# A change to a kernel

A Trainium2 kernel in Tile for eight cores. Each change is traced through the code before it is run; then its result is given, and at the end why.

## The inputs

From the reference program:

~~~python
kernel_name = 'mk_seq_preln_d2_jaxref_r8_714adf'
~~~

The reference program's inputs, by name, type and shape, before any split over the cores:

~~~text
L0_attn_x: bfloat16 [8, 512, 128]
L0_attn_w_in: bfloat16 [128, 128]
L0_attn_log_lambda: bfloat16 [128]
L0_attn_w_out: bfloat16 [128, 128]
L0_attn_D_skip: bfloat16 [128]
L0_attn_ln1_g: bfloat16 [128]
L0_attn_ln1_b: bfloat16 [128]
L0_attn_ln2_g: bfloat16 [128]
L0_attn_ln2_b: bfloat16 [128]
L0_attn_w1: bfloat16 [256, 128]
L0_attn_b1: bfloat16 [256]
L0_attn_w2: bfloat16 [128, 256]
L0_attn_b2: bfloat16 [128]
L0_ffn_router_w: bfloat16 [8, 128]
L0_ffn_w1: bfloat16 [8, 256, 128]
L0_ffn_w2: bfloat16 [8, 128, 256]
L1_attn_Wq: bfloat16 [128, 128]
L1_attn_Wk: bfloat16 [128, 128]
L1_attn_Wv: bfloat16 [128, 128]
L1_attn_Wo: bfloat16 [128, 128]
L1_ffn_gate_w: bfloat16 [128, 8]
L1_ffn_bias: bfloat16 [8]
L1_ffn_up_w: bfloat16 [8, 128, 512]
L1_ffn_up_b: bfloat16 [8, 512]
L1_ffn_down_w: bfloat16 [8, 512, 128]
L1_ffn_down_b: bfloat16 [8, 128]
L1_ffn_sw_up: bfloat16 [128, 512]
L1_ffn_sb_up: bfloat16 [512]
L1_ffn_sw_down: bfloat16 [512, 128]
L1_ffn_sb_down: bfloat16 [128]
~~~

## The kernel

This version passes the check below. Parts that the changes do not touch are left out, as marked.

~~~python
import concourse.bass as bass
from concourse import mybir
from concourse.replica_groups import get_cc_xor_peer_info
F32 = mybir.dt.float32
BF = mybir.dt.bfloat16
I32 = mybir.dt.int32
U32 = mybir.dt.uint32
AF = mybir.ActivationFunctionType
OP = mybir.AluOpType
AX = mybir.AxisListType
PSUM = bass.MemoryType.PSUM
EPS = 1e-5
LNEXP = "natural_log_exp_and_others"
GELU = "gelu_and_others"
def input_shard_spec():
    return {"L0_attn_x": (("core_a", "core_b", "hbm"), None, None)}
def kernel(tc, ins, outs):
    body(tc, ins, outs)
def body(tc, ins, outs):
    nc = tc.nc
    out = outs[0]
    ENG = mybir.EngineType
    md = tc.manual_schedule(engines={ENG.Activation, ENG.SP, ENG.PE, ENG.DVE})
    md.__enter__()
    mc = tc.manual_schedule(engines={ENG.Pool})
    mc.__enter__()
    T = 512
    NT = 4
    with (
        tc.tile_pool(name="const", bufs=1) as cp,
        tc.tile_pool(name="act", bufs=1) as ap,
        tc.tile_pool(name="work", bufs=2) as wp,
    ):
        x_nat = cp.tile([128, NT, 128], BF, name="x_nat")
        wa = cp.tile([128, 6, 128], BF, name="wa")
        fw1T = cp.tile([128, 1, 2048], BF, name="fw1T")
        fw2T = cp.tile([128, 2, 1024], BF, name="fw2T")
        upw = cp.tile([128, 9, 512], BF, name="upw")
        dww = cp.tile([128, 9, 4, 128], BF, name="dww")
        nc.sync.dma_start(x_nat[:], ins["L0_attn_x"][:].rearrange("b (n p) d -> p (b n) d", p=128))
        nc.scalar.dma_start(wa[:, 0, :], ins["L0_attn_w_in"][:])
        nc.sync.dma_start(wa[:, 1, :], ins["L0_attn_w_out"][:])
        nc.sync.dma_start(wa[:, 2:4, :], ins["L0_attn_w1"][:].rearrange("(c p) d -> p c d", p=128))
        nc.sync.dma_start(wa[:, 4:6, :], ins["L0_attn_w2"][:].rearrange("p (c d) -> p c d", c=2))
        wq4 = cp.tile([128, 4, 128], BF, name="wq4")
        for i, nme in enumerate(["L1_attn_Wq", "L1_attn_Wk", "L1_attn_Wv", "L1_attn_Wo"]):
            nc.sync.dma_start(wq4[:, i, :], ins[nme][:])
        nc.sync.dma_start_transpose(fw1T[:], ins["L0_ffn_w1"][:].rearrange("e f d -> (e f) d"))
        nc.sync.dma_start_transpose(fw2T[:], ins["L0_ffn_w2"][:].rearrange("e h f -> (e h) f"))
        nc.sync.dma_start(upw[:, 8, :], ins["L1_ffn_sw_up"][:])
        ubc = cp.tile([128, 9, 512], BF, name="ubc")
        nc.sync.dma_start(ubc[:, 8, :], ins["L1_ffn_sw_up"][:][0:1, :].to_broadcast([128, 512]))
        nc.sync.dma_start(ubc[:, 0:8, :], ins["L1_ffn_up_w"][:][:, 0:1, :].rearrange("e h i -> h e i").to_broadcast([128, 8, 512]))
        nc.sync.dma_start(dww[:, 8, :, :], ins["L1_ffn_sw_down"][:].rearrange("(c p) h -> p c h", p=128))
        nc.sync.dma_start(upw[:, 0:8, :], ins["L1_ffn_up_w"][:].rearrange("e h i -> h e i"))
        nc.sync.dma_start(dww[:, 0:8, :, :].rearrange("p e c h -> p (e c) h"), ins["L1_ffn_down_w"][:].rearrange("e (c p) h -> p (e c) h", p=128))
        vca = cp.tile([128, 4], BF, name="vca")
        vcb = cp.tile([128, 4], BF, name="vcb")
        def col(eng, tl, i, nme, w=1):
            eng.dma_start(tl[:, i:i + w], ins[nme][:].rearrange("(w d) -> d w", w=w), allow_slow_non_contiguous=True)
        col(nc.scalar, vca, 0, "L0_attn_ln1_g")
        col(nc.scalar, vca, 1, "L0_attn_ln1_b")
        nc.scalar.preload_act_table_set(LNEXP)
        eps1 = cp.tile([128, 1], F32, name="eps1")
        nc.vector.memset(eps1[:], EPS)
        eps2 = cp.tile([128, 1], F32, name="eps2")
        nc.vector.memset(eps2[:], EPS * EPS / (1 + EPS))
        pri = cp.tile([1, 8], F32, name="pri")
        for e in range(8):
            nc.vector.memset(pri[:, e:e + 1], e / 16)
        wz = cp.tile([128, 128], BF, name="wz")
        nc.vector.memset(wz[:], 0.0)
        ident = cp.tile([128, 128], BF, name="ident")
        nc.gpsimd.memset(ident[:], 0.0)
        nc.gpsimd.affine_select(ident[:], ident[:], [[-1, 128]], OP.not_equal, 1.0, base=0, channel_multiplier=1)
        col(nc.gpsimd, vca, 2, "L0_attn_log_lambda")
        col(nc.gpsimd, vca, 3, "L0_attn_D_skip")
        col(nc.gpsimd, vcb, 0, "L0_attn_ln2_g")
        col(nc.gpsimd, vcb, 1, "L0_attn_ln2_b")
        lmn = cp.tile([128, 2], F32, name="lmn")
        nc.gpsimd.tensor_scalar(lmn[:, 0:1], vca[:, 2:3], 0.0, None, OP.min)
        nc.gpsimd.tensor_scalar(lmn[:, 1:2], vca[:, 2:3], -1.0, 0.0, OP.mult, OP.min)
        col(nc.gpsimd, vcb, 2, "L0_attn_b1", 2)
        b2r = cp.tile([1, 128], BF, name="b2r")
        nc.gpsimd.dma_start(b2r[:], ins["L0_attn_b2"][:].rearrange("(o d) -> o d", o=1))
        ones = cp.tile([1, 128], BF, name="ones")
        nc.vector.memset(ones[:], 1.0)
        vrow = cp.tile([8, 128], BF, name="vrow")
        nc.gpsimd.dma_start(vrow[:], ins["L0_ffn_router_w"][:])
        gw = cp.tile([128, 8], BF, name="gw")
        nc.gpsimd.dma_start(gw[:], ins["L1_ffn_gate_w"][:])
        gwb = cp.tile([128, 8], BF, name="gwb")
        nc.gpsimd.dma_start(gwb[:], ins["L1_ffn_gate_w"][:][0:1, :].to_broadcast([128, 8]))
        gbias = cp.tile([1, 8], BF, name="gbias")
        nc.gpsimd.dma_start(gbias[:], ins["L1_ffn_bias"][:].rearrange("(o d) -> o d", o=1))
        dbias = cp.tile([9, 128], BF, name="dbias")
        nc.gpsimd.dma_start(dbias[0:8, :], ins["L1_ffn_down_b"][:])
        nc.gpsimd.dma_start(dbias[8:9, :], ins["L1_ffn_sb_down"][:].rearrange("(o d) -> o d", o=1))
        cmask = cp.tile([128, 128], BF, name="cmask")
        nc.gpsimd.memset(cmask[:], 0.0)
        nc.gpsimd.affine_select(cmask[:], cmask[:], [[-1, 128]], OP.is_ge, -1e30, base=0, channel_multiplier=1)
        VA = ap.tile([128, NT, 16, 9], BF, name="VA")
        nc.gpsimd.memset(VA[:], 1.0)
        gm = cp.tile([128, 4], BF, name="gm")
        nc.gpsimd.memset(gm[:], 0.0)
        for g in range(4):
            nc.gpsimd.memset(gm[32 * g:32 * g + 32, g:g + 1], 1.0)
        nhalf = cp.tile([128, 1], F32, name="nhalf")
        nc.gpsimd.memset(nhalf[:], -0.5)
        vc = cp.tile([128, 8], F32, name="vc")
        g1, b1l, lgl, Dsk, g2 = (vc[:, i:i + 1] for i in range(5))
        def stats(srcs, nme):
            n = len(srcs)
            st = wp.tile([128, n, 6], F32, name="st_" + nme)
            mv = wp.tile([128, n, 2], F32, name="mv_" + nme)
            for i, s in enumerate(srcs):
                nc.vector.bn_stats(st[:, i, :], s)
                nc.vector.bn_aggr(mv[:, i, :], st[:, i, :])
            return mv
        def rstd(mv, n, nme, eps=None):
            r = wp.tile([128, n], F32, name="r_" + nme)
            nc.scalar.activation(r[:], mv[:, :, 1], AF.Ln, bias=(eps or eps1)[:])
            nc.scalar.activation(r[:], r[:], AF.Exp, scale=-0.5)
            return r
        def norm(dst, src, mv, r, i, eng=None):
            (eng or nc.vector).tensor_scalar(dst, src, mv[:, i, 0:1], r[:, i:i + 1], OP.subtract, OP.mult)
        rwT = cp.tile([128, 8], BF, name="rwT")
        wqT = cp.tile([128, 4, 128], BF, name="wqT")
        wkm = cp.tile([128, 4, 128], BF, name="wkm")
        nc.gpsimd.memset(wkm[:], 0.0)
        z1T = ap.tile([128, T], BF, name="z1T")
        acc = ap.tile([128, NT, 128], F32, name="acc")
        waT = cp.tile([128, 6, 128], BF, name="waT")
        with tc.tile_pool(name="psA", bufs=1, space=PSUM) as pa:
            def pt(shape=None, dt=F32):
                return pa.tile(shape or [128, 512], dt, name="pa", tag="pa", bufs=4)
            wt2 = pa.tile([128, 1024], BF, name="wt2")
            wmt = pa.tile([128, 512], F32, name="wm")
            def fl(n):
                for _ in range(n):
                    nc.tensor.matmul(wmt[:, 0:128], wz[:], wz[:], start=True, stop=True, skip_group_check=True)
            H = (0, 1)
            zr = ap.tile([128, NT, 128], BF, name="zr")
            z0 = ap.tile([128, NT, 128], BF, name="z0")
            st0 = wp.tile([128, NT, 6], F32, name="st0")
            mv0 = wp.tile([128, NT, 2], F32, name="mv0")
            r2 = wp.tile([128, NT], F32, name="r2")
            r1 = wp.tile([128, NT], F32, name="r1")
            g1p = cp.tile([128, 1], F32, name="g1p")
            dgD = cp.tile([128, 128], BF, name="dgD")
            nmr = cp.tile([128, NT], F32, name="nmr")
            lsum = cp.tile([128, 1], F32, name="lsum")
            lam2 = cp.tile([128, 2], F32, name="lam2")
            woT = cp.tile([128, 128], BF, name="woT")
            w1g = cp.tile([128, 2, 128], BF, name="w1g")
            b1p = cp.tile([128, 2], F32, name="b1p")
            fl(24)
            wt1 = pt([128, 1024], BF)
            nc.tensor.transpose(wt1[:, 0:128], wa[:, 0, :], ident[:])
            nc.tensor.transpose(wt1[:, 128:256], wa[:, 1, :], ident[:])
            for h in H:
                for t in (2 * h, 2 * h + 1):
# ... lines 163 to 165 left out
                hs = slice(2 * h, 2 * h + 2)
                nc.scalar.activation(r2[:, hs], mv0[:, hs, 1], AF.Ln, bias=eps2[:])
                if h == 0:
                    nc.scalar.activation(lmn[:], lmn[:], AF.Exp)
                nc.scalar.activation(r2[:, hs], r2[:, hs], AF.Exp, scale=-0.5)
            nc.scalar.activation(r1[:], mv0[:, :, 1], AF.Ln, bias=eps1[:])
            nc.scalar.activation(r1[:], r1[:], AF.Exp, scale=-0.5)
            nc.vector.tensor_copy(vc[:, 0:4], vca[:])
            nc.vector.tensor_scalar(g1p[:], vca[:, 0:1], float((1 + EPS) ** -0.5), None, OP.mult)
            nc.vector.tensor_add(lsum[:], lmn[:, 0:1], lmn[:, 1:2])
            zps = []
            fl(6)
            for i in range(2):
                nc.tensor.transpose(wt2[:, i * 128:(i + 1) * 128], wa[:, 2 + i, :], ident[:])
            fl(2)
            for h in H:
                zp = pt([128, 1024], BF)
                for i in range(2):
# ... lines 184 to 187 left out
                    if t == 1:
                        nc.vector.tensor_scalar(lam2[:], lmn[:], lsum[:], None, OP.mult)
                    nc.tensor.transpose(zp[:, i * 128:(i + 1) * 128], zr[:, t, :], ident[:])
                    fl(1)
                zps.append(zp)
            nc.vector.tensor_copy(waT[:, 0, :], wt1[:, 0:128])
            nc.vector.scalar_tensor_tensor(nmr[:], mv0[:, :, 0], -1.0, r1[:], OP.mult, OP.mult)
            nc.vector.tensor_scalar(woT[:], wt1[:, 128:256], lam2[:, 1:2], None, OP.mult)
            nc.vector.tensor_scalar(dgD[:], ident[:], Dsk, None, OP.mult)
            us = []
            for h in H:
                u = ap.tile([128, 256], BF, name="u%d" % h)
                nc.scalar.activation(u[:], zps[h][:, 0:256], AF.Identity, bias=b1l, scale=g1p[:])
                us.append(u)
            hps = [pa.tile([128, 4, 128], F32, name="hp", tag="hp", bufs=2) for _ in H]
            ys = []
            prev = 0.0
            for h in H:
                up = pt()
                nc.tensor.matmul(up[:, 0:256], waT[:, 0, :], us[h][:], start=True, stop=True)
                y = ap.tile([128, 256], BF, name="ys%d" % h)
                nc.vector.tensor_tensor_scan(y[:], lam2[:, 0:1].to_broadcast([128, 256]), up[:, 0:256], prev, OP.mult, OP.add)
                prev = y[:, 255:256]
                ys.append(y)
                if h == 0:
                    fl(2)
                    for i in range(2, 4):
                        nc.tensor.transpose(wt2[:, i * 128:(i + 1) * 128], wa[:, 2 + i, :], ident[:])
            for t in range(NT):
                nc.scalar.activation(z0[:, t, :], x_nat[:, t, :], AF.Identity, bias=nmr[:, t:t + 1], scale=r1[:, t:t + 1])
            for i in range(4):
                nc.tensor.transpose(wt2[:, (4 + i) * 128:(5 + i) * 128], wq4[:, i, :], ident[:])
            nc.scalar.copy(waT[:, 2:6, :].rearrange("p a b -> p (a b)"), wt2[:, 0:512])
            fl(4)
            mvh = [wp.tile([128, 2, 2], F32, name="mvh%d" % h) for h in H]
            sth = [wp.tile([128, 2, 6], F32, name="sth%d" % h) for h in H]
            rh = [wp.tile([128, 2], F32, name="rh%d" % h) for h in H]
            for h in H:
                hp = hps[h]
                for i in range(2):
                    sl = slice(i * 128, (i + 1) * 128)
                    nc.tensor.matmul(hp[:, i, :], us[h][:, sl], dgD[:], start=i == 0, stop=False, skip_group_check=True)
                nc.tensor.matmul(hp[:, 0:2, :], ident[:], z0[:, 2 * h:2 * h + 2, :], start=False, stop=False, skip_group_check=True)
                if h == 0:
                    fl(2)
                for i in range(2):
                    sl = slice(i * 128, (i + 1) * 128)
                    nc.tensor.matmul(hp[:, i, :], ys[h][:, sl], woT[:], start=False, stop=True, skip_group_check=True)
                for i in range(2):
                    nc.vector.bn_stats(sth[h][:, i, :], hp[:, i, :])
                for i in range(2):
                    nc.vector.bn_aggr(mvh[h][:, i, :], sth[h][:, i, :])
                nc.scalar.activation(rh[h][:], mvh[h][:, :, 1], AF.Ln, bias=eps1[:])
                nc.scalar.activation(rh[h][:], rh[h][:], AF.Exp, scale=-0.5)
            psb = pt()
            for c in range(2):
                nc.tensor.matmul(psb[:, c:c + 1], waT[:, 2 + c, :], vcb[:, 1:2], start=True, stop=True)
            rps = pt([128, 1024], BF)
            nc.tensor.transpose(rps[:, 0:8], vrow[:], ident[0:8, 0:8])
            nc.scalar.copy(wqT[:].rearrange("p a b -> p (a b)"), wt2[:, 512:1024])
            nc.scalar.copy(rwT[:], rps[:, 0:8])
            nc.vector.tensor_copy(vc[:, 4:8], vcb[:])
            nc.vector.tensor_scalar(w1g[:], waT[:, 2:4, :], g2, None, OP.mult)
            for j in range(4):
                nc.gpsimd.tensor_copy(wkm[:, j, :].rearrange("p (g j d) -> p g j d", g=4, j=4)[:, :, j, :],
# ... lines 253 to 256 left out
            for h in H:
                h2 = ap.tile([128, 2, 128], BF, name="h2%d" % h)
                hq = pt([128, 1024], BF)
                for i in range(2):
                    norm(h2[:, i, :], hps[h][:, i, :], mvh[h], rh[h], i)
                    nc.tensor.transpose(hq[:, i * 128:(i + 1) * 128], h2[:, i, :], ident[:])
                    fl(2)
                nc.tensor.matmul(hps[h][:, 0:2, :], ident[:], x_nat[:, 2 * h:2 * h + 2, :], start=False, stop=False, skip_group_check=True)
                nc.tensor.matmul(hps[h][:, 0:2, :], ones[:], b2r[:].unsqueeze(1).to_broadcast([1, 2, 128]), start=False, stop=False, skip_group_check=True)
                h2T = ap.tile([128, 256], BF, name="h2T%d" % h)
# ... lines 267 to 269 left out
            for h in H:
                hid = [ap.tile([128, 256], BF, name="hid%d%d" % (h, c)) for c in range(2)]
# ... lines 272 to 281 left out
            for h in H:
# ... lines 283 to 285 left out
                stz = wp.tile([128, 2, 6], F32, name="stz%d" % h)
                mv = wp.tile([128, 2, 2], F32, name="mvz%d" % h)
# ... lines 288 to 296 left out
            for h in H:
                z1 = ap.tile([128, 2, 128], BF, name="z1%d" % h)
# ... lines 299 to 310 left out
        def stats_mv(h, nme):
            return (wp.tile([128, 2, 6], F32, name="st_%s%d" % (nme, h)), wp.tile([128, 2, 2], F32, name="mv_%s%d" % (nme, h)))
        with tc.tile_pool(name="psB", bufs=1, space=PSUM, reuse_waits="tile") as pb:
            def p2():
                return pb.tile([128, 2, 512], F32, name="p2", tag="p2", bufs=3)
            def p1(dt=F32):
                return pb.tile([128, 512] if dt == F32 else [128, 1024], dt, name="p1", tag="p1", bufs=2)
            hps, yps = [], {}
            def b_up(e):
                hp = p2()
                for h in range(2) if e == 0 else ():
                    for c in range(2):
                        nc.tensor.matmul(hp[:, c, h * 256:(h + 1) * 256], fw1T[:, 0, c * 128:(c + 1) * 128], z1T[:, h * 256:(h + 1) * 256],
                                         start=True, stop=True)
                for c in range(2) if e else ():
                    nc.tensor.matmul(hp[:, c, :], fw1T[:, 0, e * 256 + c * 128:e * 256 + (c + 1) * 128], z1T[:], start=True, stop=True)
                hps.append(hp)
            def b_down(e):
                ha = wp.tile([128, 2, T], BF, name="ha", bufs=3)
                nc.scalar.activation(ha[:], hps[e][:], AF.Gelu)
                yp = p1()
                for t in range(NT):
                    for c in range(2):
                        nc.tensor.matmul(yp[:, t * 128:(t + 1) * 128], ha[:, c, t * 128:(t + 1) * 128],
                                         fw2T[:, c, e * 128:(e + 1) * 128], start=c == 0, stop=c == 1)
                yps[e] = yp
            def b_add(e, ts):
                for t in ts:
                    nc.vector.scalar_tensor_tensor(acc[:, t, :], yps[e][:, t * 128:(t + 1) * 128], gate[:, t, e:e + 1], acc[:, t, :], OP.mult, OP.add)
# ... lines 340 to 343 left out
            lg = ap.tile([128, NT, 8], F32, name="lg")
            nc.vector.tensor_copy(lg[:].rearrange("p a b -> p (a b)"), lgp[:, 0:32])
            b_up(1)
            mx = ap.tile([128, NT, 8], F32, name="mx")
            for t in range(NT):
                nc.vector.max(mx[:, t, :], lg[:, t, :])
            m12 = ap.tile([128, NT], F32, name="m12")
            nc.vector.tensor_add(m12[:], mx[:, :, 0], mx[:, :, 1])
            mk = ap.tile([128, NT, 8], F32, name="mk")
            nc.vector.tensor_tensor(mk[:], lg[:], mx[:, :, 1:2].to_broadcast([128, NT, 8]), OP.is_ge)
            dl = ap.tile([128, NT, 8], F32, name="dl")
            nc.vector.scalar_tensor_tensor(dl[:], m12[:].unsqueeze(2).to_broadcast([128, NT, 8]), -0.5, lg[:], OP.mult, OP.add)
            tg = ap.tile([128, NT, 8], F32, name="tg")
            gate = ap.tile([128, NT, 8], F32, name="gate")
# ... lines 358 to 368 left out
            def statc(h):
                st, mv = stats_mv(h, "c")
                for i in range(2):
                    nc.vector.bn_stats(st[:, i, :], acc[:, 2 * h + i, :])
                for i in range(2):
                    nc.vector.bn_aggr(mv[:, i, :], st[:, i, :])
                mvs.append(mv)
            wb = p2()
            for _ in range(8):
                nc.tensor.matmul(wb[:, 0, :], ident[:], z1T[:], start=True, stop=True, skip_group_check=True)
            b_add(6, (0, 1))
            b_add(7, (0, 1))
# ... lines 381 to 383 left out
            z2n = [ap.tile([128, 128], BF, name="z2n%d" % t) for t in range(NT)]
# ... lines 385 to 388 left out
        x3 = ap.tile([128, NT, 128], F32, name="x3")
        z3h = [ap.tile([128, 256], BF, name="z3h%d" % h) for h in range(2)]
        evd = [nc.dram_tensor("evd%d" % h, [7, 2, 128, 128], BF) for h in range(2)]
        zts = [ap.tile([128, 128], BF, name="zts%d" % t) for t in range(NT)]
        for t in range(NT):
            nc.gpsimd.memset(zts[t][:, 0:1], 1.0)
        gwd = cp.tile([128, 8], F32, name="gwd")
        gwh = cp.tile([128, 8], BF, name="gwh")
        gwl = cp.tile([128, 8], BF, name="gwl")
# ... lines 398 to 406 left out
        with tc.tile_pool(name="psM", bufs=1, space=PSUM, reuse_waits="tile") as pmm:
            def pm(dt=F32):
                return pmm.tile([128, 512] if dt == F32 else [128, 1024], dt, name="pm", tag="pm", bufs=1)
            def po():
                return pmm.tile([128, 512], F32, name="po", tag="po", bufs=1)
            psS = tc.tile_pool(name="psS", bufs=1, space=PSUM, reuse_waits="tile")
            pc = psS.__enter__()
            def psu():
                return pc.tile([128, 2, 512], F32, name="psu", tag="psu", bufs=3)
            AC, VC = nc.scalar.copy, nc.vector.tensor_copy
            z2h = [ap.tile([128, 256], BF, name="z2h%d" % h) for h in range(2)]
            QT = [ap.tile([128, 256], BF, name="QT%d" % h) for h in range(2)]
            KT = ap.tile([128, 4, T], BF, name="KT")
            def z2T(h, eng):
                zp = pm(BF)
                for i in range(2):
                    nc.tensor.transpose(zp[:, i * 128:(i + 1) * 128], z2n[2 * h + i][:], ident[:])
                eng(z2h[h][:], zp[:, 0:256])
            def q_mm(h, dst):
                nc.tensor.matmul(dst, wqT[:, 0, :], z2h[h][:], start=True, stop=True)
            def k_mm(h, a, dst):
                for i in range(2):
                    nc.tensor.matmul(dst[:, i * 256:(i + 1) * 256], wkm[:, 2 * a + i, :], z2h[h][:], start=True, stop=True)
            def v_mm(h, dst):
                for i in range(2):
                    nc.tensor.matmul(dst[:, i * 128:(i + 1) * 128], z2h[h][:, i * 128:(i + 1) * 128], wqT[:, 2, :], start=True, stop=True)
            def q_cp(h, src):
                nc.vector.tensor_scalar(QT[h][:], src, float(8 ** -0.5), None, OP.mult)
            def k_cp(h, a, src, eng):
                eng(KT[:, 2 * a:2 * a + 2, h * 256:(h + 1) * 256], src.rearrange("p (i w) -> p i w", i=2))
            def v_cp(h, src, eng):
                eng(VA[:, 2 * h:2 * h + 2, :, 0:8], src.rearrange("p (t h d) -> p t h d", t=2, h=16))
            QM = {t: ap.tile([128, 4, 128], BF, name="QM%d" % t) for t in range(NT)}
            def q_mask(t):
                nc.gpsimd.tensor_tensor(QM[t][:], QT[t // 2][:, (t % 2) * 128:(t % 2 + 1) * 128].unsqueeze(1).to_broadcast([128, 4, 128]),
                                        gm[:].unsqueeze(2).to_broadcast([128, 4, 128]), OP.mult)
            z2T(0, AC)
            ka, kb, k1, s0 = pm(), psu(), psu(), psu()[:, 0, :]
            qp = po()
            for _ in range(3):
                nc.tensor.matmul(s0, ident[:], z1T[:], start=True, stop=True, skip_group_check=True)
            q_mm(0, qp[:, 0:256])
            nc.tensor.matmul(ka[:, 0:256], wkm[:, 0, :], z2h[0][:], start=True, stop=True)
            nc.tensor.matmul(kb[:, 0, 0:256], wkm[:, 1, :], z2h[0][:], start=True, stop=True)
            k_mm(0, 1, k1[:, 0, :])
            q_cp(0, qp[:, 0:256])
            nc.scalar.copy(KT[:, 0, 0:256], ka[:, 0:256])
            nc.vector.tensor_copy(KT[:, 1, 0:256], kb[:, 0, 0:256])
            vp = po()
            v_mm(0, vp[:, 0:256])
            nc.tensor.matmul(s0, ident[:], z1T[:], start=True, stop=True, skip_group_check=True)
            s1 = psu()[:, 0, :]
            q_mask(1)
            rs.append(rstd(mvs[1], 2, "c1"))
            k_cp(0, 1, k1[:, 0, :], AC)
            v_cp(0, vp[:, 0:256], AC)
            for t in (2, 3):
                norm(z2n[t][:], acc[:, t, :], mvs[1], rs[1], t - 2)
            pts = {}
            sk = [0]
            hooks = {}
            tl = {}
            def units(qt):
                W = (qt + 1) * 128
                hpb = 512 // W
                nb = 4 // hpb
                nm = wp.tile([128, 16], F32, name="nm")
                nm0 = wp.tile([128, 16], F32, name="nm0", bufs=1)
                P = wp.tile([128, 16, W], BF, name="P%d" % qt, bufs=1)
                PT = wp.tile([128, 16 * (qt + 1), 128], BF, name="PT%d" % qt, bufs=1)
                pts[qt] = PT
                for b in range(nb):
                    n4 = 4 * hpb
                    for a in range(2):
                        if qt == 2:
                            for g in range(2):
                                gg = 2 * a + g
                                p = b * 4 + gg
                                sv = ps1()[:, 0:W]
                                nc.tensor.matmul(sv, QM[qt][:, gg, :], KT[:, b, 0:W], start=True, stop=False, skip_group_check=True)
                                nc.tensor.matmul(sv[:, W - 128:W], ident[:], cmask[:], start=False, stop=True, skip_group_check=True)
                                nc.vector.tensor_reduce(nm[:, p:p + 1], sv, AX.X, OP.max, negate=True)
                                nc.scalar.activation(P[:, p, :], sv, AF.Exp, bias=nm[:, p:p + 1])
                            after(qt, b, a, P, PT, n4)
                            continue
                        first = sk[0] == 0
                        if first:
                            svs = [u.rearrange("p (i w) -> p i w", w=W) for u in (s0, s1)]
                        else:
                            sv = psu()[:, :, 0:hpb * W].rearrange("p g (i w) -> p g i w", w=W)
                            svs = [sv[:, g] for g in range(2)]
                        for g in range(2):
                            gg = 2 * a + g
                            gs = slice(32 * gg, 32 * gg + 32)
                            for i in range(hpb):
                                if first:
                                    nc.tensor.matmul(svs[g][:, i, :], QT[0][gs, 128:256], KT[gs, b * hpb + i, 0:W],
                                                     start=i == 0, stop=False, skip_group_check=True, tile_position=(32 * gg, 0))
                                else:
                                    nc.tensor.matmul(svs[g][:, i, :], QM[qt][:, gg, :], KT[:, b * hpb + i, 0:W], start=i == 0, stop=False, skip_group_check=True)
                            nc.tensor.matmul(svs[g][:, :, W - 128:W], ident[:], cmask[:].unsqueeze(1).to_broadcast([128, hpb, 128]),
                                             start=False, stop=True, skip_group_check=True)
                        p0 = (b * 4 + 2 * a) * hpb
                        if not first:
                            nc.vector.tensor_reduce(nm[:, p0:p0 + 2 * hpb].rearrange("p (g i) -> p g i", g=2), sv, AX.X, OP.max, negate=True)
                        for g in range(2):
                            nmx = nm0 if first and g else nm
                            if first:
                                nc.vector.tensor_reduce(nmx[:, g * hpb:(g + 1) * hpb], svs[g], AX.X, OP.max, negate=True)
                            for i in range(hpb):
                                p = p0 + g * hpb + i
                                nc.scalar.activation(P[:, p, :], svs[g][:, i, :], AF.Exp, bias=nmx[:, p:p + 1])
                        after(qt, b, a, P, PT, n4)
            def after(qt, b, a, P, PT, n4):
                if a == 1:
                    nc.sync.dma_start_transpose(PT[:, b * n4 * (qt + 1):(b + 1) * n4 * (qt + 1), :],
                                                P[:, b * n4:(b + 1) * n4, :].rearrange("p h w -> p (h w)"))
                for hk in hooks.get(sk[0], []):
                    hk()
                sk[0] += 1
            def warm(tile_, n):
                for _ in range(n):
                    nc.tensor.matmul(tile_[:], ident[:], KT[:, 0, :], start=True, stop=True, skip_group_check=True)
            def tPV(qt, b, dst=None):
                hpb = 512 // ((qt + 1) * 128)
                PT = pts[qt]
                if b == 0:
                    tl["o", qt] = dst or po()
                o = tl["o", qt]
                for g in range(4):
                    for i in range(hpb):
                        p = (b * 4 + g) * hpb + i
                        h = 4 * g + b * hpb + i
                        for kt in range(qt + 1):
                            nc.tensor.matmul(o[:, h * 9:h * 9 + 9], PT[:, p * (qt + 1) + kt, :], VA[:, kt, h, :],
                                             start=b == 0 and g == 0 and i == 0 and kt == 0, stop=kt == qt, skip_group_check=True)
            def tN(qt):
                tNa(qt)
                tNb(qt)
            def tNa(qt):
                ov = tl["o", qt][:, 0:144].rearrange("p (h d) -> p h d", h=16)
                rc = wp.tile([128, 16], F32, name="rc")
                nc.vector.reciprocal(rc[:], ov[:, :, 8])
                tl["r", qt] = ov, rc
            def tNb(qt):
                ov, rc = tl["r", qt]
                on = wp.tile([128, 16, 8], BF, name="on")
                nc.vector.tensor_mul(on[:], ov[:, :, 0:8], rc[:].unsqueeze(2).to_broadcast([128, 16, 8]))
                tl["on", qt] = on
            def tT(qt, eng=None):
                op_ = pm(BF)
                nc.tensor.transpose(op_[:, 0:128], tl["on", qt][:].rearrange("p h d -> p (h d)"), ident[:])
                oT = wp.tile([128, 128], BF, name="oT")
                (eng or VC)(oT[:], op_[:, 0:128])
                tl["oT", qt] = oT
            def tX(qt, act=False, split=False):
                wo = pm()
                nc.tensor.matmul(wo[:, 0:128], tl["oT", qt][:], wqT[:, 3, :], start=True, stop=True)
                nc.vector.tensor_add(x3[:, qt, :], acc[:, qt, :], wo[:, 0:128])
                mv = stats([x3[:, qt, :]], "t")
                zt = zts[qt]
                if act:
                    r = rstd(mv, 1, "t")
                    tl["n", qt] = lambda: norm(zt[:, 1:128], x3[:, qt, 1:128], mv, r, 0)
                    return
                r = wp.tile([128, 1], F32, name="r_t2")
                nc.gpsimd.tensor_scalar(r[:], mv[:, 0, 1:2], EPS, None, OP.add)
                nc.gpsimd.tensor_tensor(r[:], r[:], nhalf[:], OP.pow)
                tl["n", qt] = lambda: norm(zt[:, 1:128], x3[:, qt, 1:128], mv, r, 0, None if split else nc.gpsimd)
                if not split:
                    tl["n", qt]()
            TL = [[1, 3], [0, 2]]
            WHERE = {t: (h, i) for h in range(2) for i, t in enumerate(TL[h])}
            def tZ(qt):
                h, i = WHERE[qt]
                zq = pm(BF)
                nc.tensor.transpose(zq[:, 0:128], zts[qt][:], ident[:])
                nc.vector.tensor_copy(z3h[h][:, i * 128:(i + 1) * 128], zq[:, 0:128])
            h1 = {}
            def h1b():
                h1["qv"], h1["k"] = po(), pm()
                q_mm(1, h1["qv"][:, 0:256])
                k_mm(1, 0, h1["k"][:])
                q_cp(1, h1["qv"][:, 0:256])
                q_mask(3)
                q_mask(0)
                q_mask(2)
                k_cp(1, 0, h1["k"][:], AC)
            def h1c():
                k = pm()
                k_mm(1, 1, k[:])
                k_cp(1, 1, k[:], VC)
            def h1d():
                v_mm(1, h1["qv"][:, 256:512])
                v_cp(1, h1["qv"][:, 256:512], VC)
            hooks.update({
                0: [lambda: z2T(1, VC)],
                1: [h1b],
                3: [h1c],
                4: [h1d],
                8: [lambda: tPV(1, 0)],
                9: [lambda: tPV(1, 1)],
                12: [lambda: tN(1)],
                13: [lambda: tT(1), lambda: tPV(3, 0), lambda: tPV(3, 1)],
                14: [lambda: tX(1), lambda: tPV(3, 2)],
                15: [lambda: tPV(3, 3)],
                16: [lambda: tN(3), lambda: tZ(1)],
                17: [lambda: tT(3, AC)],
                19: [lambda: tX(3, True)],
                20: [lambda: tl["n", 3](), lambda: warm(pm(), 4)],
                21: [lambda: tZ(3), lambda: tPV(2, 0), lambda: warm(pm(), 4)],
            })
            for qt in (1, 3, 0):
                units(qt)
            psS.__exit__(None, None, None)
            psS = tc.tile_pool(name="psT", bufs=1, space=PSUM, reuse_waits="tile")
            pc1 = psS.__enter__()
            def ps1():
                return pc1.tile([128, 512], F32, name="ps1", tag="ps1", bufs=6)
            units(2)
            nc.scalar.preload_act_table_set(GELU)
            psS.__exit__(None, None, None)
            psD = tc.tile_pool(name="psD", bufs=1, space=PSUM, reuse_waits="tile")
            pd = psD.__enter__()
            def d2():
                return pd.tile([128, 2, 512], F32, name="d2", tag="d2", bufs=2)
            def d1():
                return pd.tile([128, 512], F32, name="d1", tag="d1", bufs=2)
            mines = [ap.tile([128, 128], BF, name="mine%d" % t) for t in range(NT)]
            SH = 8
            st = [{}, {}]
            def route_mm(h):
                z3 = z3h[h]
                lgp = pm()
                for t in range(2):
                    nc.tensor.matmul(lgp[:, t * 8:t * 8 + 8], z3[:, t * 128:(t + 1) * 128], gwh[:], start=True, stop=False)
                    nc.tensor.matmul(lgp[:, t * 8:t * 8 + 8], z3[:, t * 128:(t + 1) * 128], gwl[:], start=False, stop=True)
                sc = wp.tile([128, 2, 8], F32, name="sc")
                nc.scalar.activation(sc[:].rearrange("p a b -> p (a b)"), lgp[:, 0:16], AF.Tanh, scale=0.5)
                w9 = wp.tile([128, 2, 9], BF, name="w9")
                nc.gpsimd.memset(w9[:, :, 8:9], 1.0)
                st[h].update(sc=sc, w9=w9, acc2=wp.tile([128, 2, 128], F32, name="acc2"))
            def route_mask(h):
                sc = st[h]["sc"]
                nc.vector.tensor_scalar(sc[:], sc[:], 0.5, 0.5, OP.mult, OP.add)
                yield
                mx2 = wp.tile([128, 2, 8], F32, name="mx2")
                for t in range(2):
                    nc.vector.max(mx2[:, t, :], sc[:, t, :])
                yield
                mk2 = wp.tile([128, 2, 8], BF, name="mk2")
                nc.vector.tensor_tensor(mk2[:], sc[:], mx2[:, :, 1:2].to_broadcast([128, 2, 8]), OP.is_ge)
                st[h].update(mx2=mx2, mk2=mk2)
                yield
            def key_mm(h, kp):
                for t in range(2):
                    nc.tensor.matmul(kp[0:1, 0:8], st[h]["w9"][:, 0, 8:9], st[h]["mk2"][:, t, :], start=t == 0, stop=t == 1)
                st[h]["kp"] = kp
            def route_idx(h):
                key = wp.tile([1, 8], F32, name="key")
                nc.vector.scalar_tensor_tensor(key[:], st[h]["kp"][0:1, 0:8], 0.0, pri[:], OP.is_gt, OP.add)
                yield
                srt = wp.tile([1, 8], F32, name="srt")
                nc.vector.max(srt[:], key[:])
                yield
                idx = wp.tile([1, 16], U32, name="idx")
                nc.vector.max_index(idx[:, 8:16], srt[:], key[:])
                nc.vector.tensor_scalar(idx[:, 0:8].bitcast(I32), srt[:], 1.0, None, OP.is_lt)
                st[h]["idx"] = idx
                yield
            def route_w(h):
                sc, mx2, w9 = st[h]["sc"], st[h]["mx2"], st[h]["w9"]
                den = wp.tile([128, 2, 1], F32, name="den")
# ... lines 680 to 683 left out
                scd = wp.tile([128, 2, 8], F32, name="scd")
                nc.vector.tensor_mul(scd[:], sc[:], den[:].to_broadcast([128, 2, 8]))
                yield
                w2g = wp.tile([128, 2, 8], F32, name="w2g")
# ... lines 688 to 692 left out
            def routerT(h):
                wtb = pm(BF)
                for t in range(2):
                    nc.tensor.transpose(wtb[0:9, t * 128:(t + 1) * 128], st[h]["w9"][:, t, :], ident[:])
                wT = wp.tile([9, 256], BF, name="wT")
                st[h]["wT"] = wT
                nc.vector.tensor_copy(wT[:], wtb[0:9, 0:256])
            def d_bias(h):
                bp = po()
                for t in range(2):
                    nc.tensor.matmul(bp[:, t * 128:(t + 1) * 128], st[h]["wT"][:, t * 128:(t + 1) * 128], dbias[:],
                                     start=t == 0, stop=True, skip_group_check=True)
                acc2 = st[h]["acc2"][:].rearrange("p a b -> p (a b)")
                nc.vector.tensor_add(acc2, acc2, bp[:, 0:256])
            gens = []
            def step(n=1):
                for _ in range(n):
                    while gens:
                        try:
                            next(gens[0])
                            break
                        except StopIteration:
                            gens.pop(0)
            def load(h):
                _, v = nc.values_load_multi_w_load_instructions(
                    st[h]["idx"][0:1, 4:12].bitcast(I32), min_val=0, max_val=7,
                    skip_runtime_bounds_check_because="comparison results and indices of the maxima of eight entries")
                st[h]["f4"], st[h]["f6"] = v[0], v[2]
                for k in range(4):
                    st[h]["v", k] = v[4 + k]
            def load2(h, k):
                _, v = nc.values_load_multi_w_load_instructions(
                    st[h]["idx"][0:1, 8 + k:10 + k].bitcast(I32), engines=[ENG.PE, ENG.DVE], min_val=0, max_val=7,
                    skip_runtime_bounds_check_because="indices of the maxima of eight entries")
                st[h]["v", k], st[h]["v", k + 1] = v
            def d_up(h, k):
                ha = wp.tile([128, 4, 256], BF, name="hb2", bufs=6)
                hp = d2()
                e = slice(SH, SH + 1) if k == SH else bass.ds(st[h]["v", k], 1)
                for c in range(4):
                    nc.tensor.matmul(hp[:, c // 2, (c % 2) * 256:(c % 2 + 1) * 256], upw[:, e, c * 128:(c + 1) * 128], z3h[h][:], start=True, stop=True)
                nc.scalar.activation(ha[:].rearrange("p (a c) t -> p a (c t)", a=2), hp[:], AF.Gelu)
                st[h]["ha", k] = ha
            def d_down(h, k, nstep=1, fill=0):
                ha, acc2, w2g = st[h]["ha", k], st[h]["acc2"], st[h].get("w2g")
                yp = d1()
                warm(yp, fill)
                e = slice(SH, SH + 1) if k == SH else bass.ds(st[h]["v", k], 1)
                for t in range(2):
                    for c in range(4):
                        nc.tensor.matmul(yp[:, t * 128:(t + 1) * 128], ha[:, c, t * 128:(t + 1) * 128], dww[:, e, c, :],
                                         start=c == 0 and t == 0, stop=c == 3, skip_group_check=True)
                if k == SH:
                    st[h]["yp"] = yp
                    return
                for t in range(2):
                    nc.vector.scalar_tensor_tensor(acc2[:, t, :], yp[:, t * 128:(t + 1) * 128], w2g[:, t, bass.ds(st[h]["v", k], 1)],
                                                   acc2[:, t, :], OP.mult, OP.add)
                    step(nstep)
            def acc_init(h):
                nc.scalar.copy(st[h]["acc2"][:].rearrange("p a b -> p (a b)"), st[h]["yp"][:, 0:256])
            def d_extra(h):
                def pair(k):
                    load2(h, k)
                    for i in range(2):
                        d_up(h, k + i)
                    for i in range(2):
                        d_down(h, k + i, 0)
                with tc.If(st[h]["f4"] == 0, preferred_fallthrough_block=False):
                    pair(4)
                    with tc.If(st[h]["f6"] == 0, preferred_fallthrough_block=False):
                        pair(6)
            def d_fin(h):
                acc2 = st[h]["acc2"]
                am = wp.tile([128, 2], F32, name="am")
                nc.vector.tensor_reduce(am[:], acc2[:], AX.X, OP.max, apply_absolute_value=True)
                yield
                nc.vector.tensor_scalar(am[:], am[:], 1e-5, None, OP.add)
                yield
                nc.vector.reciprocal(am[:], am[:])
                yield
                for t in range(2):
                    nc.vector.scalar_tensor_tensor(mines[TL[h][t]][:], acc2[:, t, :], am[:, t:t + 1], x3[:, TL[h][t], :], OP.mult, OP.add)
                    yield
            route_mm(0)
            d_up(0, SH)
            tPV(0, 0, d1())
            gens.append(route_mask(0))
            step(3)
# ... lines 782 to 845 left out
        def store(h):
            t0 = TL[h][0]
            dst = out[1:8, :, :].rearrange("r (a b p) d -> r a b (p d)", a=2, b=2)
            dst = dst[:, :, 1] if h == 0 else dst[:, :, 0]
            nc.sync.dma_start(dst, evd[h][:].rearrange("r i p d -> r i (p d)"))
        def own(t):
            nc.sync.dma_start(out[0, t * 128:(t + 1) * 128, :], mines[t][:])
        GO = TL[0] + TL[1]
# ... lines 854 to 877 left out
~~~

## The check

Each version is built for the chip and then run in the instruction-level simulator with its race detector on. The run must end, and the outputs must be finite and agree with the reference within bounds. A version can fail by a data race, a semaphore race, a deadlock, NaN or inf, wrong values, a read of memory that it has not written, or a refusal by the build. The simulator fills memory that was never written with NaN and refuses most reads of bytes that still belong to an earlier tile. Tile gives a tile its slot at its first write; tiles of one tag take their slots in the order in which the code first writes them, while other ready work may be reordered; a deadlock over slots is found when the kernel is built.

## Change 1, to the kernel above

~~~diff
--- before.py
+++ after.py
@@ -105,6 +105,9 @@
         nc.gpsimd.memset(gm[:], 0.0)
         for g in range(4):
             nc.gpsimd.memset(gm[32 * g:32 * g + 32, g:g + 1], 1.0)
+        sel = cp.tile([8, 8, 128], BF, name="sel")
+        nc.gpsimd.memset(sel[:], 0.0)
+        nc.gpsimd.affine_select(sel[:], sel[:], [[-1, 8], [0, 128]], OP.not_equal, 1.0, base=0, channel_multiplier=1)
         nhalf = cp.tile([128, 1], F32, name="nhalf")
         nc.gpsimd.memset(nhalf[:], -0.5)
         vc = cp.tile([128, 8], F32, name="vc")
@@ -517,6 +520,35 @@
                                 p = p0 + g * hpb + i
                                 nc.scalar.activation(P[:, p, :], svs[g][:, i, :], AF.Exp, bias=nmx[:, p:p + 1])
                         after(qt, b, a, P, PT, n4)
+            folds = []
+            def units0():
+                P = wp.tile([128, 16, 128], BF, name="P0", bufs=1)
+                PT = wp.tile([128, 16, 128], BF, name="PT0", bufs=1)
+                pts[0] = PT
+                def fold(a, sv, nb):
+                    tp = pm(BF)
+                    nc.tensor.transpose(tp[0:8, 0:128], nb[:], ident[:])
+                    nT = wp.tile([8, 128], BF, name="nT")
+                    AC(nT[:], tp[0:8, 0:128])
+                    for g in range(2):
+                        nc.tensor.matmul(sv[:, g, :], nT[:], sel[:, 4 * g:4 * g + 4, :].rearrange("p h w -> p (h w)"), start=False, stop=True, skip_group_check=True)
+                    nc.scalar.activation(P[:, 8 * a:8 * a + 8, :].rearrange("p (g h) w -> p g (h w)", g=2), sv, AF.Exp)
+                for a in range(2):
+                    sv = psu()[:]
+                    s4 = sv.rearrange("p g (i w) -> p g i w", w=128)
+                    for g in range(2):
+                        for i in range(4):
+                            nc.tensor.matmul(s4[:, g, i, :], QM[0][:, 2 * a + g, :], KT[:, i, 0:128], start=i == 0, stop=False, skip_group_check=True)
+                        nc.tensor.matmul(s4[:, g], ident[:], cmask[:].unsqueeze(1).to_broadcast([128, 4, 128]), start=False, stop=False, skip_group_check=True)
+                    nb = wp.tile([128, 8], BF, name="nb")
+                    nc.vector.tensor_reduce(nb[:].rearrange("p (g i) -> p g i", g=2), s4, AX.X, OP.max, negate=True)
+                    folds.append(lambda a=a, sv=sv, nb=nb: fold(a, sv, nb))
+                    sk[0] += 1
+                folds[0]()
+                def last():
+                    folds[1]()
+                    nc.sync.dma_start_transpose(PT[:], P[:].rearrange("p h w -> p (h w)"))
+                return last
             def after(qt, b, a, P, PT, n4):
                 if a == 1:
                     nc.sync.dma_start_transpose(PT[:, b * n4 * (qt + 1):(b + 1) * n4 * (qt + 1), :],
@@ -606,18 +638,18 @@
                 4: [h1d],
                 8: [lambda: tPV(1, 0)],
                 9: [lambda: tPV(1, 1)],
-                12: [lambda: tN(1)],
-                13: [lambda: tT(1), lambda: tPV(3, 0), lambda: tPV(3, 1)],
-                14: [lambda: tX(1), lambda: tPV(3, 2)],
-                15: [lambda: tPV(3, 3)],
-                16: [lambda: tN(3), lambda: tZ(1)],
-                17: [lambda: tT(3, AC)],
+                14: [lambda: tl["last"](), lambda: tN(1), lambda: tT(1), lambda: tPV(3, 0), lambda: tPV(3, 1)],
+                15: [lambda: tX(1), lambda: tPV(3, 2)],
+                16: [lambda: tPV(3, 3)],
+                17: [lambda: tN(3), lambda: tZ(1)],
+                18: [lambda: tT(3, AC)],
                 19: [lambda: tX(3, True)],
                 20: [lambda: tl["n", 3](), lambda: warm(pm(), 4)],
                 21: [lambda: tZ(3), lambda: tPV(2, 0), lambda: warm(pm(), 4)],
             })
-            for qt in (1, 3, 0):
-                units(qt)
+            units(1)
+            units(3)
+            tl["last"] = units0()
             psS.__exit__(None, None, None)
             psS = tc.tile_pool(name="psT", bufs=1, space=PSUM, reuse_waits="tile")
             pc1 = psS.__enter__()
~~~

### Trace

1. Hunks in order.
   - Hunk 1 adds `sel` [8, 8, 128] BF in pool `cp`, filled on the Pool engine.
   - Hunk 2 adds `units0`: `P0`, `PT0`, tags `nT` and `nb`, two `psu` tiles, a `pm` tile per fold, and `folds`.
   - Hunk 3 moves hooks 12, 13, 14, 15, 16 and 17 to 14 through 18, and puts `tl["last"]()` first in hook 14.
   - It also replaces the loop by `units(1)`, `units(3)` and `tl["last"] = units0()`.

2. What does `sel` hold? The select value is p - h, with step 0 over the 128 columns. `OP.not_equal` keeps 0.0 where p differs from h and fills 1.0 where they are equal. Every byte is first written by `nc.gpsimd.memset(sel[:], 0.0)`. Pool works on SBUF only here. The cost is 2048 bytes per partition, a small growth.

3. Shapes in `fold`. `nb` [128, 8] BF is transposed into `tp[0:8, 0:128]`, also BF, so the transpose writes its input dtype, with unit step and even length. `nT` is [8, 128]. The matmul takes `nT` as lhsT and `sel[:, 4 * g:4 * g + 4, :]` as [8, 512], both on partitions 0 to 7, and writes [128, 512] fp32, exactly one bank. Output (q, h, w) is the sum over p of nT[p, q] * sel[p, 4g+h, w], which is nb[q, 4g+h].
   For a = 0, g = 1, i = 2 the reduce wrote column 6, `sel` picks row 6, and the exponent goes to P row 6. For a = 1, g = 1, i = 3 it goes to P row 15. The replaced code had p0 = 2a * 4 and p = p0 + 4g + i, the same index that `tPV(0, 0, ...)` reads with b = 0 and hpb = 4.

4. Accumulation bits. In each bank g, i = 0 has `start=True` and clears the bank; it writes columns 0 to 127 and sets their bits. Trips i = 1 to 3 find clear bits and overwrite. The mask matmul covers all 512 columns and adds. The fold matmul, `start=False`, then finds all 512 bits set and adds. Nothing else writes that bank with `start=True` as long as the slot stays with the tile, which step 7 tests.

5. Is the DVE reduce between mask and fold a hazard? It reads a group whose last matmul has `stop=False`. The Trainium skill's PSUM page says that a synchronised read in the middle of a group is allowed and that `last_mm` has no effect. The PE fold write depends on `nb` through the transpose and `nT`, so it comes after the DVE read of the same banks. ACT reads `sv` after both fold matmuls. All these accesses are traced tile accesses, so Tile supplies the waits. The matmuls carry `skip_group_check=True`.

6. Does a bf16 maximum spoil the values or the build? The same rounded `nb` applies to every column of a row, so it is a common factor, and the ones column of `VA` gives the divisor from the same P. Rounding a maximum of 40 moves the exponent by at most about 0.13, so P stays bounded. Masked columns are near -1e30 and give 0. The reduction is `OP.max`, which selects rather than sums; output rounding is not an accumulation at low precision. Whether the builder objects to a bf16 output here is not visible.

7. Can `folds[1]` still use its `psu` tile inside `units(2)`? `psS.__exit__` comes before hook 14, and `psT` with six one-bank `ps1` tiles lies over the same six banks (`pm` and `po` hold the other two).
   Count `psu` tiles by first write: s0, kb, k1 are the first three; s1 is the fourth. s1 is written before s0 is last read, so it must take a slot already freed, and kb's is released first. `units(1)` then makes three more, `units(3)` eight, `units0` two.
   With s0, kb, k1 in slots 0, 1, 2, s1 goes to 1, and the next tiles go 2, 0, 1 repeating as the oldest is freed: the eleventh of them is in slot 0, the twelfth (a = 0) in 1 and the thirteenth (a = 1) in 2. So the held tile is on banks 4 and 5 of that space, or 2 and 3 if slots simply rotated by call.

8. Follow `units(2)` by hand. sk is 14 at entry: 4 from `units(1)`, 8 from `units(3)`, 2 from the `sk[0] += 1` lines. Its first trip, b = 0, a = 0, writes `ps1` tiles 0 and 1, banks 0 and 1, then hook 14 runs the fold. Tiles 2 and 3 come in trip 15, tiles 4 and 5 in trip 16. So the fold and its ACT read precede, on PE and in trace order, the first `ps1` write over the held banks.
   The pool carries `reuse_waits="tile"`, so `ps1` tiles 0 and 1 need wait only for tiles they overlap. A whole-pool wait would make PE wait on its own later fold; the named option points away from that. The remaining doubt is an access issued after the pool's exit, whose treatment the printed code does not show elsewhere.

9. `pm` has one slot. In `units0`, `tp` comes after the `h1c` tile, which `k_cp(1, 1, k[:], VC)` has read. In hook 14, `tp` is read by `AC(nT[:], ...)` before `tT(1)` asks for `pm`; PE then waits on ACT, and ACT's copy needs only the transpose. No cycle.

10. `po` has one slot too. `tl["o", 1]` is written at sk 8 and 9 and now read by `tN(1)` in hook 14, before `tPV(3, 0)` takes the slot in that hook. `tPV(3, 3)` is at 16, `tN(3)` at 17, `tT(3, AC)` at 18, `tX(3, True)` at 19, and `tPV(2, 0)` takes `po` at 21. `tX(1)` at 15 writes `zts[1]` before `tZ(1)` at 17. PT3 transposes were issued by sk 11.

11. Readers of P0. `folds[0]` writes rows 0 to 7, `folds[1]` rows 8 to 15, then one sync transpose covers all 16. `PT0` is read after `units(2)`, by `tPV(0, 0, d1())`. `QM[0]` was written by `q_mask(0)` in `h1b` at sk 1. The transposes all stay on the SP queue, so no second transposing stream appears. The ACT functions are copy and Exp, both before the GELU preload.

12. Left-out lines 782 to 845 and the route parts are untouched by the diff.

13. Weighing. Values, indices, slots and hook order close. The riskiest new access is the fold's write to `sv[:, g, :]` after `psS` has closed; trip 14 touching only `ps1` banks 0 and 1, with `reuse_waits="tile"`, closes it as far as printed lines show. Should that handoff wait on the whole pool, the build would find a deadlock; a bookkeeping refusal is second. The forecast is a pass, with moderate confidence.

Verdict before the run: it passes the check (chance of passing: 62 in 100).

### Result

The version deadlocked.

~~~text
concourse.bass_interp.DeadlockException: Deadlock detected!
Core 0, ins I-1029, BassTilePoolBoundary (release boundary of pool psS) from kernel.py::653 deadlocked waiting for instruction I-1051, InstMatmult from kernel.py::534 to complete in instruction I-1029
Core 0, ins I-1029, BassTilePoolBoundary (release boundary of pool psS) from kernel.py::653 deadlocked waiting for instruction I-1052, InstMatmult from kernel.py::534 to complete in instruction I-1029
Core 0, ins I-1029, BassTilePoolBoundary (release boundary of pool psS) from kernel.py::653 deadlocked waiting for instruction I-1053, InstActivation from kernel.py::535 to complete in instruction I-1029
Core 0, ins I-1029, BassTilePoolBoundary (release boundary of pool psS) from kernel.py::653 deadlocked waiting for instruction I-2654, BassTileRelease from test.py::541 to start in instruction I-1029
Core 0, ins I-1030, BassTilePoolBoundary (alloc boundary of pool psT) from kernel.py::655 deadlocked waiting for instruction I-1029, BassTilePoolBoundary (release boundary of pool psS) from kernel.py::653 to start in instruction I-1030
Core 0, ins I-1038, InstMatmult from kernel.py::489 deadlocked waiting for instruction I-1030, BassTilePoolBoundary (alloc boundary of pool psT) from kernel.py::655 to complete in instruction I-1038
Core 0, ins I-1039, InstMatmult from kernel.py::490 deadlocked waiting for instruction I-1030, BassTilePoolBoundary (alloc boundary of pool psT) from kernel.py::655 to complete in instruction I-1039
Core 0, ins I-1039, InstMatmult from kernel.py::490 deadlocked waiting for instruction I-1038, InstMatmult from kernel.py::489 to start in instruction I-1039
Core 0, ins I-1040, InstTensorReduce from kernels/tile_own_64d4fe493
~~~

## Trying a fix

I-1029, the release boundary of `psS`, waits for I-1051 and I-1052, the two fold matmuls, and for I-1053, the fold's Exp. I-1030, the alloc boundary of `psT`, waits for I-1029. I-1038 and I-1039, a `ps1` score matmul and its mask matmul, wait for I-1030. The message is cut at I-1040. Trip 14 issues its `ps1` matmuls before `after` runs hook 14, and PE keeps program order, so the held fold stands behind matmuls that wait for it. Step 8 named this cycle and dismissed it by `reuse_waits="tile"`. The line at fault is `tl["last"]()` in hook 14. The repair must issue every `psS` access before `psS.__exit__`. Calling `last` right after `units0` does so; `folds[0]` and all other printed `psu` uses already precede the exit.

~~~diff
--- before.py
+++ after.py
@@ -639,5 +639,5 @@
                 8: [lambda: tPV(1, 0)],
                 9: [lambda: tPV(1, 1)],
-                14: [lambda: tl["last"](), lambda: tN(1), lambda: tT(1), lambda: tPV(3, 0), lambda: tPV(3, 1)],
+                14: [lambda: tN(1), lambda: tT(1), lambda: tPV(3, 0), lambda: tPV(3, 1)],
                 15: [lambda: tX(1), lambda: tPV(3, 2)],
                 16: [lambda: tPV(3, 3)],
@@ -651,4 +651,5 @@
             units(3)
             tl["last"] = units0()
+            tl["last"]()
             psS.__exit__(None, None, None)
             psS = tc.tile_pool(name="psT", bufs=1, space=PSUM, reuse_waits="tile")
~~~

Both folds and their Exp now precede the exit of `psS`, so its boundary waits only for earlier instructions. The second `tp` takes the single `pm` slot after `AC` has read the first, and `nT` and `nb` have two buffers each. Hook counts stay 14 to 21, and no new space is used. The remaining risk is a fault that the deadlock hid, such as the bf16 maximum or the late fold into an open group; both look sound. Chance of passing: 88 in 100.

The patched version passed the check.

The run confirms that issuing `folds[1]` before `psS.__exit__` cures the fault for the check; the patched version was not run on a chip. It keeps `units0`, `sel`, the bf16 `nb` and the folded maximum. It gives up deferring the second fold into trip 14 of `units(2)`, and with it the work that would have stood between the two folds. The two hunks serve one move and were tested only together. The try's "must issue every `psS` access before `psS.__exit__`" is stronger than the message shows: the cycle also needs the fold to stand behind a `ps1` access, as it does here behind the `ps1` matmuls on PE.

## Why change 1 failed

The rule that decides comes from the message: a pool's release boundary waits for the accesses to its tiles, also for those issued after the exit, and the allocation boundary of a next pool that lies over the same banks waits for that release. The option `reuse_waits="tile"` did not remove this wait. The ring closes on PE, where the fold's matmuls stand behind the `ps1` matmuls of trip 14; that link is read from the code, since the message is cut before it. Before the change, `units(0)` finished its `psu` accesses ahead of `psS.__exit__`, so nothing behind a `ps1` write was waited for.

On a chip. The build stops while the instructions are being ordered, so no program exists and nothing reaches a chip.

The trace in hindsight. Step 8 went wrong. It described the ring, "A whole-pool wait would make PE wait on its own later fold", then set it aside with "the named option points away from that". No printed line says that `reuse_waits="tile"` removes the boundary between pools; the name alone was taken as evidence. Its bank check, that trip 14 touches only `ps1` banks 0 and 1, does not bear on a wait between whole pools.

The printed code gave a warning: among the printed `psu` tiles, the deferred fold is the first access past that exit. Step 8 noticed this novelty too, and step 13 still called it closed; its "hook order close" is false for the same reason.

The recounts hold: thirteen `psu` tiles after s1, and sk 14 at entry to `units(2)`. Step 9's "No cycle" is right for `pm` alone. The run of the patched version showed no second fault, and steps 3, 4 and 6 on the fold's indices, accumulation and bf16 maximum agree with it.

To carry over. When a change defers work through a closure or hook, check whether it runs after the exit of the pool that owns its tiles and behind the next pool's first write on an engine held in program order. An option such as `reuse_waits="tile"` is not evidence that the pool boundary is gone.
